# A change to a kernel

A Trainium2 kernel in Tile for eight cores. Each change is traced through the code before it is run; then its result is given, and at the end why.

## The inputs

From the reference program:

~~~python
kernel_name = 'mk_xattn_seq_d1_seqx_r4_0fcf36'
~~~

The reference program's inputs, by name, type and shape, before any split over the cores:

~~~text
x: bfloat16 [16, 256, 512]
ctx_2048: bfloat16 [16, 256, 512]
L0_xattn_Wq: bfloat16 [256, 256]
L0_xattn_Wk: bfloat16 [256, 256]
L0_xattn_Wv: bfloat16 [256, 256]
L0_xattn_Wo: bfloat16 [256, 256]
L0_xattn_ln_q_g: bfloat16 [256]
L0_xattn_ln_q_b: bfloat16 [256]
L0_xattn_ln_kv_g: bfloat16 [256]
L0_xattn_ln_kv_b: bfloat16 [256]
L0_xattn_ffn_ln_g: bfloat16 [256]
L0_xattn_ffn_ln_b: bfloat16 [256]
L0_xattn_W1: bfloat16 [256, 512]
L0_xattn_b1: bfloat16 [512]
L0_xattn_W2: bfloat16 [512, 256]
L0_xattn_b2: bfloat16 [256]
~~~

## The kernel

This version passes the check below.

~~~python
import math
import numpy as np
import ml_dtypes
import concourse.bass as bass
import concourse.tile as tile
from concourse import mybir
from concourse.libnrt import get_dma_mask_from_physical, logical_to_physical_core_id
BF = mybir.dt.bfloat16
F32 = mybir.dt.float32
I32 = mybir.dt.int32
ALU = mybir.AluOpType
ACT = mybir.ActivationFunctionType
AX = mybir.AxisListType
ET = mybir.EngineType
C, T, H, DH, NB = 256, 512, 16, 16, 2
EPS = 1e-5
SAFE_QK2 = 57600.0
def input_shard_spec():
    ax = ("core_a", "core_b", "hbm")
    return {"x": (ax, None, None), "ctx_2048": (ax, None, None)}
def _consts():
    pos = np.arange(T, dtype=np.float64)[:, None]
    div = np.exp(np.arange(0, C, 2, dtype=np.float64) * (-math.log(10000.0) / C))
    ang = pos * div
    pe = np.zeros((T, C))
    pe[:, 0::2] = np.sin(ang)
    pe[:, 1::2] = np.cos(ang)
    pe = pe.T.reshape(2, 128, T).transpose(1, 0, 2).reshape(128, 2 * T)
    ident = np.eye(128)
    mean = np.full((128, 128), 1.0 / C)
    ones = np.ones((128, 128))
    blk = np.zeros((128, 8))
    blk[np.arange(128), np.arange(128) // 16] = 1.0
    small = np.concatenate([ident, mean, ones, blk], axis=1)
    return pe.astype(ml_dtypes.bfloat16), small.astype(ml_dtypes.bfloat16), blk.astype(np.float32)
def kernel(tc: tile.TileContext, ins: dict, outs: list) -> None:
    nc = tc.nc
    W = {k.replace("L0_xattn_", ""): v for k, v in ins.items()}
    x_d, c_d, out_d = ins["x"], ins["ctx_2048"], outs[0]
    pe_np, small_np, mask_np = _consts()
    pe_d, small_d = nc.inline_tensor(pe_np, name="pe_tab"), nc.inline_tensor(small_np, name="small_tab")
    mask_d = nc.inline_tensor(mask_np, name="mask_tab")
    from contextlib import ExitStack
    with ExitStack() as es:
        pool = lambda name, bufs, **k: es.enter_context(tc.tile_pool(name=name, bufs=bufs, **k))
        cst = pool("cst", 1)
        wk = pool("wk", 2)
        pp = pool("pp", 10)
        psS = pool("psS", 3, space=bass.MemoryType.PSUM)
        psV = pool("psV", 1, space=bass.MemoryType.PSUM)
        psM = pool("psM", 1, space=bass.MemoryType.PSUM)
        pieces = [(0, 0, T), (1, 0, 256), (1, 256, 256)]
        land = [cst.tile([128, 8, 2 * n], BF, name=f"land{i}") for i, (_, _, n) in enumerate(pieces)]
        cc = es.enter_context(
            tc.collective(replica_groups=[list(range(8))], shared_outs=[l[:] for l in land], sems=3)
        )
        es.enter_context(tc.manual_schedule(engines={ET.Activation, ET.DVE, ET.PE, ET.Pool}))
        mm = nc.tensor.matmul
        V, G, A = nc.vector, nc.gpsimd, nc.scalar
        xr = [cst.tile([128, 2, T], BF, name=f"xr{b}") for b in range(NB)]
        cr = [cst.tile([128, 2, T], BF, name=f"cr{b}") for b in range(NB)]
        pe = cst.tile([128, 2, T], BF, name="pe")
        small = cst.tile([128, 392], BF, name="small")
        mask = cst.tile([128, 8], F32, name="mask")
        wqkv = cst.tile([128, 2, 3, C], BF, name="wqkv")
        vec = {}
        view = lambda d, b: d[b].rearrange("(k p) t -> p k t", p=128)
        ldw = lambda eng, i, n: eng.dma_start(out=wqkv[:, :, i, :], in_=W[n].rearrange("(k p) c -> p k c", p=128))
        def ldv(eng, n):
            k = 4 if n == "b1" else 2
            vec[n] = cst.tile([128, k], BF, name="v_" + n)
            eng.dma_start(out=vec[n][:], in_=W[n].rearrange("(k p) -> p k", p=128))
        nc.sync.dma_start(out=xr[0][:], in_=view(x_d, 0))
        A.dma_start(out=pe[:], in_=pe_d[:].rearrange("p (k t) -> p k t", k=2))
        nc.sync.dma_start(out=small[:], in_=small_d[:])
        A.dma_start(out=cr[0][:], in_=view(c_d, 0))
        ldw(nc.sync, 0, "Wq")
        ldv(A, "ln_q_g")
        ldw(nc.sync, 1, "Wk")
        for n in ("ln_kv_g", "ln_q_b"):
            ldv(G, n)
        G.dma_start(out=mask[:], in_=mask_d[:])
        ldw(nc.sync, 2, "Wv")
        nc.sync.dma_start(out=cr[1][:], in_=view(c_d, 1))
        nc.sync.dma_start(out=xr[1][:], in_=view(x_d, 1))
        wo = cst.tile([128, 2, C], BF, name="wo")
        w1 = cst.tile([128, 2, 2 * C], BF, name="w1")
        w2 = cst.tile([128, 4, C], BF, name="w2")
        A.preload_act_table_set("natural_log_exp_and_others")
        ident, meanm, ones, blk = (small[:, 0:128], small[:, 128:256], small[:, 256:384], small[:, 384:392])
        QM = [cst.tile([128, H, T], BF, name=f"QM{b}") for b in range(NB)]
        KA = [[cst.tile([128, T], BF, name=f"KA{b}{e}") for e in range(2)] for b in range(NB)]
        KB = [[cst.tile([128, T], BF, name=f"KB{b}{e}") for e in range(2)] for b in range(NB)]
        VA = [cst.tile([128, 4, H, 17], BF, name=f"VA{b}") for b in range(NB)]
        neghalf = cst.tile([128, 4], F32, name="neghalf")
        zero = cst.tile([128, T], BF, name="zero")
        V.memset(zero[:], 0.0)
        V.memset(neghalf[:], -0.5)
        V.memset(QM[0][:, 4:8, :], 0.0)
        for b in range(NB):
            G.memset(VA[b][:, :, :, 16:17], 1.0)
            for e in range(2):
                V.memset(KB[b][e][0:64, :], 1.0)
        zb = lambda n: zero[:].unsqueeze(1).to_broadcast([128, n, T])
        nc.sync.dma_start(out=QM[0][:, 8:16, :], in_=zb(8))
        nc.sync.dma_start(out=QM[1][:], in_=zb(16))
        nc.sync.dma_start(out=wo[:], in_=W["Wo"].rearrange("(k p) c -> p k c", p=128))
        nc.sync.dma_start(out=w1[:], in_=W["W1"].rearrange("(k p) c -> p k c", p=128))
        nc.sync.dma_start(out=w2[:], in_=W["W2"].rearrange("(k p) c -> p k c", p=128))
        for n in ("ln_kv_b", "ffn_ln_g", "ffn_ln_b", "b1", "b2"):
            ldv(G, n)
        def misc(shape, dt=F32, big=False):
            if big:
                return psS.tile(shape, dt, name="S")
            return psM.tile(shape, dt, name="M")
        wc = cst.tile([128, 2, 3, C], BF, name="wc")
        w1c = cst.tile([128, 2, 2 * C], BF, name="w1c")
        bq = cst.tile([128, 2], F32, name="bq")
        b1f = cst.tile([128, 4], F32, name="b1f")
        b2f = cst.tile([128, 2], F32, name="b2f")
        gf = cst.tile([128, 2], F32, name="gf")
        bqf = cst.tile([128, 2], F32, name="bqf")
        bvc = cst.tile([128, 2], BF, name="bvc")
        gkf = cst.tile([128, 2], F32, name="gkf")
        def matvec(ps, w, v, n):
            for m in range(n):
                for k in range(2):
                    mm(ps[:, m : m + 1], w[:, k, m * 128 : m * 128 + 128], v[:, k : k + 1], start=k == 0, stop=k == 1)
        def prep_w1():
            wg = wk.tile([128, 2, 2 * C], BF, name="wg1", bufs=1)
            for k in range(2):
                V.tensor_scalar(wg[:, k, :], w1[:, k], vec["ffn_ln_g"][:, k : k + 1], None, ALU.mult)
            yield
            ps = misc([128, T])
            for k in range(2):
                mm(ps[:], meanm, wg[:, k, :], start=k == 0, stop=k == 1)
            for k in range(2):
                V.tensor_tensor(w1c[:, k], wg[:, k, :], ps[:], ALU.subtract)
            yield
        def prep_bias():
            ps = misc([128, 8])
            matvec(ps[:, 0:2], wqkv[:, :, 2, :], vec["ln_kv_b"], 2)
            matvec(ps[:, 2:6], w1, vec["ffn_ln_b"], 4)
            V.tensor_copy(bvc[:], ps[:, 0:2])
            V.tensor_tensor(b1f[:], ps[:, 2:6], vec["b1"][:], ALU.add)
            V.tensor_copy(b2f[:], vec["b2"][:])
            yield
            ps = misc([128, 2])
            matvec(ps, wo, bvc, 2)
            V.tensor_tensor(bqf[:], ps[:], vec["ln_q_b"][:], ALU.add)
            yield
        def stat_mm(ps, xp, sq, n):
            for i, src in enumerate((xp, sq)):
                for t in range(n // 128):
                    for k in range(2):
                        mm(ps[:, i, t : t + 1], src[:, k, t * 128 : t * 128 + 128], meanm[:, 0:1], start=k == 0, stop=k == 1)
        def rstd(ps, n, act=False):
            nt = n // 128
            st = wk.tile([128, 2, 4], F32, name="st", bufs=4)
            V.tensor_copy(st[:, :, :nt], ps[:, :, :nt])
            nm2 = wk.tile([128, 4], F32, name="nm2")
            V.scalar_tensor_tensor(nm2[:, :nt], st[:, 0, :nt], -1.0, st[:, 0, :nt], ALU.mult, ALU.mult)
            ve = wk.tile([128, 4], F32, name="ve")
            V.scalar_tensor_tensor(ve[:, :nt], st[:, 1, :nt], EPS, nm2[:, :nt], ALU.add, ALU.add)
            rs = wk.tile([128, 4], F32, name="rs", bufs=4)
            if act:
                ln = wk.tile([128, 4], F32, name="ln")
                A.activation(ln[:, :nt], ve[:, :nt], ACT.Ln)
                A.activation(rs[:, :nt], ln[:, :nt], ACT.Exp, scale=-0.5)
            else:
                G.tensor_tensor(rs[:, :nt], ve[:, :nt], neghalf[:, :nt], ALU.pow)
            return st, rs
        def diag(col, n):
            dg = wk.tile([128, T], BF, name="dg")
            for t in range(n // 128):
                V.tensor_scalar(dg[:, t * 128 : t * 128 + 128], ident, col[:, t : t + 1], None, ALU.mult)
            return dg
        def proj(ps, i, e, src):
            for k in range(2):
                mm(ps, wc[:, k, i, e * 128 : e * 128 + 128], src[:, k, :], start=k == 0, stop=k == 1)
        rq = [cst.tile([128, 2, T], BF, name=f"rq{b}") for b in range(NB)]
        bcs = [cst.tile([128, 3, T], BF, name=f"bcs{b}") for b in range(NB)]
        qcs = [cst.tile([128, 2, T], BF, name=f"qc{b}") for b in range(NB)]
        cp = [cst.tile([128, 2, T], BF, name=f"cp{b}") for b in range(NB)]
        xp = [cst.tile([128, 2, T], BF, name=f"xp{b}") for b in range(NB)]
        prod = cst.tile([1, 2], F32, name="prod")
        flag = cst.tile([1, 1], I32, name="flag")
        st_x, rs_x, rs_c = {}, {}, {}
        def k_done(b, e):
            G.tensor_copy(KB[b][e][64:128, :], KA[b][e][64:128, :])
        def q_mask(b, e, qt, j, E=V):
            E.tensor_scalar(QM[b][:, 8 * e + j, :], qt, bq[:, e : e + 1], mask[:, j : j + 1], ALU.add, ALU.mult)
        def q_done(b, e, qt, js):
            V.tensor_scalar(qcs[b][:, e, :], qt, bq[:, e : e + 1], None, ALU.add)
            for j in js:
                nc.sync.dma_start(out=QM[b][16 * j : 16 * j + 16, 8 * e + j, :], in_=qcs[b][16 * j : 16 * j + 16, e, :])
        def job_k(b, e):
            ps = misc([128, T])
            proj(ps[:], 1, e, cp[b])
            V.tensor_tensor(KA[b][e][:], ps[:], bcs[b][:, 0, :], ALU.mult)
            k_done(b, e)
        def job_q(b, e):
            ps = misc([128, T])
            proj(ps[:], 0, e, xp[b])
            qt = wk.tile([128, T], BF, name="qt")
            V.tensor_tensor(qt[:], ps[:], bcs[b][:, 1, :], ALU.mult)
            q_done(b, e, qt[:], range(8))
        def job_v(b, tt):
            ps = misc([128, 2, C])
            for t in range(2):
                kt = tt * 2 + t
                for k in range(2):
                    mm(ps[:, t, :], cp[b][:, k, kt * 128 : kt * 128 + 128], wc[:, k, 2, :], start=k == 0, stop=k == 1)
            for t in range(2):
                kt = tt * 2 + t
                V.tensor_scalar(
                    VA[b][:, kt, :, 0:16], ps[:, t, :].rearrange("p (h d) -> p h d", h=H), rs_c[b][:, kt : kt + 1], None, ALU.mult
                )
        def job_bc(b, i, col):
            dg = diag(col, T)
            yield
            ps = misc([128, T])
            mm(ps[:], ones, dg[:], start=True, stop=True)
            V.tensor_copy(bcs[b][:, i, :], ps[:])
            yield
        def job_mr(b):
            mr = wk.tile([128, 4], F32, name="mr")
            V.tensor_tensor(mr[:], st_x[b][:, 0, :], rs_x[b][:], ALU.mult)
            yield from job_bc(b, 2, mr)
        def job_res(b):
            for k in range(2):
                G.tensor_tensor(rq[b][:, k, :], xp[b][:, k, :], bcs[b][:, 1, :], ALU.mult)
                G.tensor_tensor(rq[b][:, k, :], rq[b][:, k, :], bcs[b][:, 2, :], ALU.subtract)
            yield
            yield
            yield
            yield
            yield
            for k in range(2):
                V.tensor_scalar(rq[b][:, k, :], rq[b][:, k, :], gf[:, k : k + 1], bqf[:, k : k + 1], ALU.mult, ALU.add)
            yield
        sqq = {}
        def job_sq(b):
            sqq[b] = wk.tile([128, 2, 2, T], BF, name="sqq", bufs=1)
            E = V if b else G
            for e in range(2):
                E.tensor_tensor(sqq[b][:, 1, e], KA[b][e][:], KA[b][e][:], ALU.mult)
            E.tensor_tensor(sqq[b][:, 0], qcs[b][:], qcs[b][:], ALU.mult)
        def job_check(b):
            ps = misc([128, 2, 4, 2, 8])
            for i in range(2):
                for t in range(4):
                    for e in range(2):
                        mm(ps[:, i, t, e, :], sqq[b][:, i, e, t * 128 : t * 128 + 128], blk, start=True, stop=True)
            mx = wk.tile([128, 2], BF, name="mx")
            V.tensor_reduce(mx[:], ps[:].rearrange("p i t h e -> p i (t h e)"), AX.X, ALU.max)
            yield
            ps = misc([1, 2, 128])
            for i in range(2):
                mm(ps[:, i, :], mx[:, i : i + 1], ident, start=True, stop=True)
            m2 = wk.tile([1, 2], F32, name="m2")
            V.tensor_reduce(m2[:], ps[:], AX.X, ALU.max)
            V.tensor_tensor(prod[:, b : b + 1], m2[:, 0:1], m2[:, 1:2], ALU.mult)
            if b:
                mxp = wk.tile([1, 1], F32, name="mxp")
                V.tensor_reduce(mxp[:], prod[:], AX.X, ALU.max)
                V.tensor_scalar(flag[:], mxp[:], SAFE_QK2, None, ALU.is_gt)
            yield
        sq = [wk.tile([128, 2, T], BF, name="sq") for _ in range(2)]
        wg = wk.tile([128, 2, 3, C], BF, name="wg0", bufs=1)
        pa = psS.tile([128, 2, T], F32, name="S")
        pb = psS.tile([128, 2, T], F32, name="S")
        pc = psS.tile([128, 2, T], F32, name="S")
        qraw = wk.tile([128, T], BF, name="qraw", bufs=1)
        kraw = wk.tile([128, T], BF, name="kraw", bufs=1)
        def wgain(i, g, eng):
            for k in range(2):
                if eng == "act":
                    A.activation(wg[:, k, i, :], wqkv[:, k, i, :], ACT.Copy, scale=g[:, k : k + 1])
                else:
                    V.tensor_scalar(wg[:, k, i, :], wqkv[:, k, i, :], g[:, k : k + 1], None, ALU.mult)
        def wcentre(i, ps, part):
            for k in range(2):
                if part == 0:
                    mm(ps, meanm, wg[:, k, i, :], start=k == 0, stop=k == 1)
                else:
                    V.tensor_tensor(wc[:, k, i, :], wg[:, k, i, :], ps, ALU.subtract)
        pw = psV.tile([128, T], F32, name="pv")
        def warm(n):
            for _ in range(n):
                mm(pw[:], zero[:, 0:128], zero[:], start=True, stop=True)
        def diag2(col):
            dg = wk.tile([128, T], BF, name="dg")
            for t in range(4):
                o = dg[:, t * 128 : t * 128 + 128]
                if t < 2:
                    V.tensor_scalar(o, ident, col[:, t : t + 1], None, ALU.mult)
                else:
                    A.activation(o, ident, ACT.Copy, scale=col[:, t : t + 1])
            return dg
        warm(10)
        for k in range(2):
            V.tensor_tensor(xp[0][:, k], xr[0][:, k], pe[:, k], ALU.add)
        A.activation(sq[0][:, 0], xp[0][:, 0], ACT.Square)
        V.tensor_tensor(sq[0][:, 1], xp[0][:, 1], xp[0][:, 1], ALU.mult)
        for k in range(2):
            V.tensor_tensor(cp[0][:, k], cr[0][:, k], pe[:, k], ALU.add)
            A.activation(sq[1][:, k], cp[0][:, k], ACT.Square)
        V.tensor_copy(gkf[:], vec["ln_kv_g"][:])
        wgain(0, vec["ln_q_g"], "dve")
        pst = psM.tile([128, 2, 2, 4], F32, name="M")
        stat_mm(pst[:, 0], xp[0], sq[0], T)
        wcentre(0, pa[:, 0, 0:C], 0)
        warm(1)
        stat_mm(pst[:, 1], cp[0], sq[1], T)
        st_x[0], rs_x[0] = rstd(pst[:, 0], T, True)
        wgain(1, gkf, "act")
        wcentre(0, pa[:, 0, 0:C], 1)
        wcentre(1, pa[:, 1, 0:C], 0)
        dgx = diag2(rs_x[0])
        proj(pb[:, 0, :], 0, 0, xp[0])
        mm(pc[:, 0, :], ones, dgx[:], start=True, stop=True)
        warm(2)
        A.copy(qraw[:], pb[:, 0, :])
        _, rs_c[0] = rstd(pst[:, 1], T, True)
        wcentre(1, pa[:, 1, 0:C], 1)
        psb = psM.tile([128, 2], F32, name="M")
        matvec(psb, wqkv[:, :, 0, :], vec["ln_q_b"], 2)
        V.tensor_copy(bq[:], psb[:])
        proj(pb[:, 1, :], 1, 0, cp[0])
        qt0 = wk.tile([128, T], BF, name="qt")
        V.tensor_tensor(qt0[:], qraw[:], pc[:, 0, :], ALU.mult)
        dgc = diag2(rs_c[0])
        A.copy(kraw[:], pb[:, 1, :])
        warm(2)
        mm(pc[:, 1, :], ones, dgc[:], start=True, stop=True)
        warm(2)
        for j in range(2):
            q_mask(0, 0, qt0[:], j)
        for j in range(2, 4):
            q_mask(0, 0, qt0[:], j, G)
        for o in range(2):
            V.tensor_tensor(KA[0][0][:, o * 256 : o * 256 + 256], kraw[:, o * 256 : o * 256 + 256],
                            pc[:, 1, o * 256 : o * 256 + 256], ALU.mult)
        k_done(0, 0)
        wgain(2, gkf, "act")
        A.copy(bcs[0][:, 1, :], pc[:, 0, :])
        A.copy(bcs[0][:, 0, :], pc[:, 1, :])
        q_done(0, 0, qt0[:], range(4, 8))
        def ksel(b, h):
            return (KA if h % 8 < 4 else KB)[b][h // 8]
        def fill(b):
            for e in range(2):
                V.memset(KA[b][e][64:65, :], 1.0)
            for h in range(H):
                row = 64 if h % 8 < 4 else 0
                mt = wk.tile([128, 4, 128], BF, name="mt", bufs=1)
                V.memset(mt[:], 0.0)
                for t in range(4):
                    ps = psM.tile([128, T], F32, name="M")
                    mm(ps[:], QM[b][:, h, t * 128 : t * 128 + 128], ksel(b, h)[:], start=True, stop=True)
                    V.tensor_reduce(mt[:, t, row : row + 1], ps[:], AX.X, ALU.max, negate=True)
                ps = psM.tile([128, T], F32, name="M")
                for t in range(4):
                    mm(ps[:, t * 128 : t * 128 + 128], mt[:, t], ident, start=True, stop=True)
                V.tensor_tensor(QM[b][:, h, :], QM[b][:, h, :], ps[:], ALU.add)
        ctx = [cst.tile([128, n // 128, C], BF, name=f"ctx{i}") for i, (_, _, n) in enumerate(pieces)]
        class Unit:
            def __init__(self, piece, pair, kk):
                self.b, self.q0, self.nq = pieces[piece]
                self.piece, self.pair, self.kk = piece, pair, kk
                self.kpb = T // self.nq if self.nq in (128, 256) else 1
                self.ctx = ctx[piece]
            def tiles(self):
                for jj in range(2):
                    for m in range(self.kpb):
                        yield jj, 2 * self.pair + jj, self.kk * self.kpb + m, m * self.nq
            def qk(self, S=None):
                self.S = S if S is not None else psS.tile([128, 2, T], F32, name="S")
                for jj, h, kt, o in self.tiles():
                    mm(self.S[:, jj, o : o + self.nq], ksel(self.b, h)[:, kt * 128 : kt * 128 + 128],
                       QM[self.b][:, h, self.q0 : self.q0 + self.nq], start=True, stop=True)
            def ex(self):
                n = self.nq * self.kpb
                self.P = pp.tile([128, 2, T], BF, name="P")
                A.activation(self.P[:, :, :n], self.S[:, :, :n], ACT.Exp, scale=0.25)
            def pvm(self, state):
                ntq = self.nq // 128
                g = self.pair // 2
                first = self.pair % 2 == 0 and self.kk == 0
                if first:
                    state["pv"] = psV.tile([128, ntq, 4, 17], F32, name="pv")
                pv = state["pv"]
                for jj, h, kt, o in self.tiles():
                    for t in range(ntq):
                        mm(pv[:, t, h % 4, :], self.P[:, jj, o + t * 128 : o + t * 128 + 128], VA[self.b][:, kt, h, :],
                           start=first, stop=kt == 3, skip_group_check=True)
                        first = False
                if self.pair % 2 == 1 and self.kk == 4 // self.kpb - 1:
                    rc = wk.tile([128, 4, 4], F32, name="rc")
                    V.reciprocal(rc[:, :ntq], pv[:, :, :, 16])
                    V.tensor_tensor(
                        self.ctx[:, :, 64 * g : 64 * g + 64].rearrange("p t (j d) -> p t j d", j=4),
                        pv[:, :, :, 0:16],
                        rc[:, :ntq].unsqueeze(3).to_broadcast([128, ntq, 4, 16]),
                        ALU.mult,
                    )
        def units(piece):
            nq = pieces[piece][2]
            kpb = T // nq if nq in (128, 256) else 1
            return [Unit(piece, p, kk) for p in range(8) for kk in range(4 // kpb)]
        ob = [cst.tile([128, 2, n], BF, name=f"ob{i}") for i, (_, _, n) in enumerate(pieces)]
        hs = [cst.tile([128, 4, n], BF, name=f"hs{i}") for i, (_, _, n) in enumerate(pieces)]
        hp = [cst.tile([128, 4, n], F32, name=f"hp{i}") for i, (_, _, n) in enumerate(pieces[:2])]
        rr = [cst.tile([128, 2, n], BF, name=f"rr{i}") for i, (_, _, n) in enumerate(pieces)]
        cT = [cst.tile([128, 2, n], BF, name=f"cT{i}") for i, (_, _, n) in enumerate(pieces)]
        rz = [cst.tile([128, 2, n], BF, name=f"rz{i}") for i, (_, _, n) in enumerate(pieces)]
        rsr = {}
        def p_tr(i, ks=(0, 1), big=False):
            ntq = pieces[i][2] // 128
            tp = misc([128, 2, T], BF, big=big)
            for k in ks:
                for t in range(ntq):
                    nc.tensor.transpose(tp[:, k, t * 128 : t * 128 + 128], ctx[i][:, t, k * 128 : k * 128 + 128], ident)
            n = pieces[i][2]
            V.tensor_copy(cT[i][:, ks[0] : ks[-1] + 1, :], tp[:, ks[0] : ks[-1] + 1, :n])
        def p_wo(i, ms):
            b, q0, n = pieces[i]
            ps = misc([128, len(ms), n])
            for a, m in enumerate(ms):
                for k in range(2):
                    mm(ps[:, a, :], wo[:, k, m * 128 : m * 128 + 128], cT[i][:, k, :], start=k == 0, stop=k == 1)
            sl = slice(ms[0], ms[-1] + 1)
            V.tensor_tensor(rr[i][:, sl, :], ps[:], rq[b][:, sl, q0 : q0 + n], ALU.add)
        def p_sq(i):
            sq = wk.tile([128, 2, T], BF, name="sq")
            G.tensor_tensor(sq[:, :, : pieces[i][2]], rr[i][:], rr[i][:], ALU.mult)
            return sq
        def p_stat(i, sq):
            n = pieces[i][2]
            ps = misc([128, 2, 4])
            stat_mm(ps, rr[i], sq, n)
            rsr[i] = rstd(ps, n)[1]
        def p_bc(i):
            n = pieces[i][2]
            dg = diag(rsr[i], n)
            yield
            ps = misc([128, T])
            mm(ps[:, :n], ones, dg[:, :n], start=True, stop=True)
            bc = wk.tile([128, T], BF, name="bcr")
            V.tensor_copy(bc[:, :n], ps[:, :n])
            for k in range(2):
                V.tensor_tensor(rz[i][:, k, :], rr[i][:, k, :], bc[:, :n], ALU.mult)
            yield
        def w1_mm(ps, i, m):
            for k in range(2):
                mm(ps, w1c[:, k, m * 128 : m * 128 + 128], rz[i][:, k, :], start=k == 0, stop=k == 1)
        def p_w1(i, ms):
            n = pieces[i][2]
            ps = misc([128, len(ms), n])
            for a, m in enumerate(ms):
                w1_mm(ps[:, a, :], i, m)
            for a, m in enumerate(ms):
                V.tensor_scalar(hp[i][:, m, :], ps[:, a, :], b1f[:, m : m + 1], None, ALU.add)
        def gelu(i):
            A.activation(hs[i][:], hp[i][:], ACT.Gelu)
        def p_w2(i, ms, big=False):
            n = pieces[i][2]
            ps = misc([128, len(ms), n], big=big)
            for a, m in enumerate(ms):
                for k in range(4):
                    mm(ps[:, a, :], w2[:, k, m * 128 : m * 128 + 128], hs[i][:, k, :], start=k == 0, stop=k == 3)
            for a, m in enumerate(ms):
                V.scalar_tensor_tensor(ob[i][:, m, :], ps[:, a, :], b2f[:, m : m + 1], rr[i][:, m, :], ALU.add, ALU.add)
        def send(i):
            b, q0, n = pieces[i]
            dst = lambda k: out_d[:, k * 128 : k * 128 + 128, q0 : q0 + n].rearrange("(r b) p t -> b p r t", b=2)[b]
            for arm in tc.SwitchCoreId([ET.Pool, ET.SP], n=128):
                rank = arm.logical % 8
                to = logical_to_physical_core_id(arm.logical - rank, arm.node_id_4)
                me = int(arm) % 128
                if rank:
                    cc.remote_dma(
                        land[i][:, rank, :], ob[i][:].rearrange("p k t -> p (k t)"), remote_sem=cc.sems[i],
                        pid=to % 8, routing_id=arm.pa.rid, dma_engine_mask=get_dma_mask_from_physical(me, to),
                    )
                else:
                    cc.wait_entry_barrier(synchronizes=[land[i][:]])
                    tot = 0
                    for r in range(1, 8):
                        src = logical_to_physical_core_id(arm.logical + r, arm.node_id_4)
                        tot += bin(get_dma_mask_from_physical(src, to)).count("1")
                    cc.wait_inc(cc.sems[i], tot, acquire=[land[i][:]])
                    for k in range(2):
                        nc.sync.dma_start(out=dst(k)[:, 0], in_=ob[i][:, k, :])
                        nc.sync.dma_start(out=dst(k)[:, 1:8], in_=land[i][:, 1:8, k * n : k * n + n])
        U = units(0) + units(1) + units(2)
        n0, n1 = len(units(0)), len(units(0)) + len(units(1))
        at = {}
        def put(u, f):
            at.setdefault(u, []).append(f)
        def spread(us, make):
            box = []
            def go():
                if not box:
                    box.append(make())
                next(box[0])
            for u in us:
                put(u, go)
        def v0():
            psv = misc([128, C])
            wcentre(2, psv[:], 0)
            wcentre(2, psv[:], 1)
        sqs = {}
        def sq1(src, key):
            sqs[key] = wk.tile([128, 2, T], BF, name="sq")
            G.tensor_tensor(sqs[key][:], src[:], src[:], ALU.mult)
        def stat1(src, key):
            ps = misc([128, 2, 4])
            stat_mm(ps, src, sqs[key], T)
            return rstd(ps, T)
        def stat1c():
            rs_c[1] = stat1(cp[1], "c")[1]
        def stat1x():
            st_x[1], rs_x[1] = stat1(xp[1], "x")
        def add1(dst, src):
            V.tensor_tensor(dst[:], src[:], pe[:], ALU.add)
        put(0, v0)
        put(0, lambda: add1(cp[1], cr[1]))
        put(0, lambda: sq1(cp[1], "c"))
        put(1, lambda: job_v(0, 0))
        put(1, lambda: add1(xp[1], xr[1]))
        put(1, lambda: sq1(xp[1], "x"))
        put(2, lambda: job_v(0, 1))
        put(3, lambda: job_k(0, 1))
        put(4, lambda: job_q(0, 1))
        put(6, stat1c)
        put(8, stat1x)
        put(8, lambda: job_sq(0))
        spread((9, 11), lambda: job_bc(1, 0, rs_c[1]))
        spread((11, 12), lambda: job_bc(1, 1, rs_x[1]))
        put(13, lambda: job_k(1, 0))
        put(14, lambda: job_q(1, 0))
        put(15, lambda: job_k(1, 1))
        put(16, lambda: job_q(1, 1))
        put(17, lambda: job_sq(1))
        spread((17, 19), lambda: job_check(0))
        put(18, lambda: job_v(1, 0))
        spread((21, 23), lambda: job_check(1))
        put(22, lambda: job_v(1, 1))
        put(23, lambda: V.tensor_copy(gf[:], vec["ln_q_g"][:]))
        spread((23, 25), lambda: job_mr(0))
        spread((26, 28), prep_bias)
        spread((24, 27), prep_w1)
        spread((29, 31, 32, 33, 34, 35), lambda: job_res(0))
        spread((32, 34), lambda: job_mr(1))
        spread((35, 36, 37, 38, 39, 42), lambda: job_res(1))
        a = n0
        put(a + 2, lambda: p_tr(0))
        put(a + 4, lambda: p_wo(0, (0,)))
        put(a + 5, lambda: p_wo(0, (1,)))
        put(a + 5, lambda: sqs.__setitem__("r0", p_sq(0)))
        put(a + 9, lambda: p_stat(0, sqs["r0"]))
        spread((a + 11, a + 12), lambda: p_bc(0))
        for m in range(4):
            put(a + 14 + m, lambda m=m: p_w1(0, (m,)))
        a = n1
        put(a + 2, lambda: p_tr(1))
        put(a + 3, lambda: p_wo(1, (0, 1)))
        put(a + 3, lambda: sqs.__setitem__("r1", p_sq(1)))
        put(a + 5, lambda: p_stat(1, sqs["r1"]))
        spread((a + 7, a + 8), lambda: p_bc(1))
        put(a + 9, lambda: p_w1(1, (0, 1)))
        put(a + 10, lambda: p_w1(1, (2, 3)))
        def gelus():
            gelu(0)
            gelu(1)
            A.preload_act_table_set("natural_log_exp_and_others")
        put(a + 11, gelus)
        put(a + 12, lambda: p_w2(0, (0,)))
        put(a + 13, lambda: p_w2(0, (1,)))
        put(a + 13, lambda: send(0))
        U[0].qk()
        U[1].qk()
        state = {}
        done = 0
        for i, u in enumerate(U):
            u.ex()
            if i + 2 < len(U):
                U[i + 2].qk()
            lag = 4 if i < 8 else 1
            if i + 1 == n0:
                lag = 0
            while done <= i - lag:
                U[done].pvm(state)
                done += 1
            for f in at.get(i, ()):
                f()
            if i + 1 == n0:
                val = nc.values_load(flag[0:1, 0:1], engines=[ET.PE, ET.DVE, ET.Activation], min_val=0, max_val=1,
                                     skip_runtime_bounds_check_because="a comparison writes 0 or 1")
                with tc.If(val != 0):
                    fill(0)
                    st2 = {}
                    for w in units(0):
                        w.qk()
                        w.ex()
                        w.pvm(st2)
                    fill(1)
                    for w in U[n0 : n0 + 2]:
                        w.qk(w.S)
        p_tr(2, (0,))
        while done < len(U):
            U[done].pvm(state)
            done += 1
        p_tr(2, (1,))
        b, q0, n = pieces[2]
        ps = psS.tile([128, 2, n], F32, name="S")
        for m in range(2):
            for k in range(2):
                mm(ps[:, m, :], wo[:, k, m * 128 : m * 128 + 128], cT[2][:, k, :], start=k == 0, stop=k == 1)
        V.tensor_tensor(rr[2][:], ps[:], rq[b][:, :, q0 : q0 + n], ALU.add)
        sq2 = wk.tile([128, 2, T], BF, name="sq")
        V.tensor_tensor(sq2[:, :, :n], rr[2][:], rr[2][:], ALU.mult)
        ps = misc([128, 2, 4])
        stat_mm(ps, rr[2], sq2, n)
        _, rs = rstd(ps, n, True)
        dg = diag(rs, n)
        p_w2(1, (0, 1), True)
        send(1)
        pbc = misc([128, T])
        mm(pbc[:, :n], ones, dg[:, :n], start=True, stop=True)
        V.tensor_tensor(rz[2][:], rr[2][:], pbc[:, :n].unsqueeze(1).to_broadcast([128, 2, n]), ALU.mult)
        dum = wk.tile([128, 4], F32, name="dum")
        A.activation(dum[:], neghalf[:], ACT.Gelu)
        ph = [psS.tile([128, 2, T], F32, name="S") for _ in range(2)]
        po = psS.tile([128, 2, T], F32, name="S")
        hm = [ph[0][:, 0, :n], ph[0][:, 1, :n], ph[1][:, 0, :n], ph[1][:, 1, :n]]
        for m in range(4):
            w1_mm(hm[m], 2, m)
            A.activation(hs[2][:, m, :], hm[m], ACT.Gelu, bias=b1f[:, m : m + 1])
        for k in range(4):
            for m in range(2):
                mm(po[:, m, :n], w2[:, k, m * 128 : m * 128 + 128], hs[2][:, k, :], start=k == 0, stop=k == 3)
        for m in range(2):
            V.scalar_tensor_tensor(ob[2][:, m, :], po[:, m, :n], b2f[:, m : m + 1], rr[2][:, m, :], ALU.add, ALU.add)
        send(2)
~~~

## The check

Each version is built for the chip and then run in the instruction-level simulator with its race detector on. The run must end, and the outputs must be finite and agree with the reference within bounds. A version can fail by a data race, a semaphore race, a deadlock, NaN or inf, wrong values, a read of memory that it has not written, or a refusal by the build. The simulator fills memory that was never written with NaN and refuses most reads of bytes that still belong to an earlier tile. Tile gives a tile its slot at its first write; tiles of one tag take their slots in the order in which the code first writes them, while other ready work may be reordered; a deadlock over slots is found when the kernel is built.

## Change 1, to the kernel above

~~~diff
--- before.py
+++ after.py
@@ -271,8 +271,8 @@
         pa = psS.tile([128, 2, T], F32, name="S")
         pb = psS.tile([128, 2, T], F32, name="S")
         pc = psS.tile([128, 2, T], F32, name="S")
-        qraw = wk.tile([128, T], BF, name="qraw", bufs=1)
-        kraw = wk.tile([128, T], BF, name="kraw", bufs=1)
+        qraw = wk.tile([128, 2, T], BF, name="qraw", bufs=1)
+        kraw = wk.tile([128, 2, T], BF, name="kraw", bufs=1)
         def wgain(i, g, eng):
             for k in range(2):
                 if eng == "act":
@@ -311,7 +311,6 @@
         pst = psM.tile([128, 2, 2, 4], F32, name="M")
         stat_mm(pst[:, 0], xp[0], sq[0], T)
         wcentre(0, pa[:, 0, 0:C], 0)
-        warm(1)
         stat_mm(pst[:, 1], cp[0], sq[1], T)
         st_x[0], rs_x[0] = rstd(pst[:, 0], T, True)
         wgain(1, gkf, "act")
@@ -320,33 +319,37 @@
         dgx = diag2(rs_x[0])
         proj(pb[:, 0, :], 0, 0, xp[0])
         mm(pc[:, 0, :], ones, dgx[:], start=True, stop=True)
-        warm(2)
-        A.copy(qraw[:], pb[:, 0, :])
+        pq1 = psV.tile([128, T], F32, name="pv")
+        proj(pq1[:], 0, 1, xp[0])
+        A.copy(qraw[:, 0, :], pb[:, 0, :])
         _, rs_c[0] = rstd(pst[:, 1], T, True)
         wcentre(1, pa[:, 1, 0:C], 1)
         psb = psM.tile([128, 2], F32, name="M")
         matvec(psb, wqkv[:, :, 0, :], vec["ln_q_b"], 2)
         V.tensor_copy(bq[:], psb[:])
         proj(pb[:, 1, :], 1, 0, cp[0])
+        pk1 = psM.tile([128, T], F32, name="M")
+        proj(pk1[:], 1, 1, cp[0])
         qt0 = wk.tile([128, T], BF, name="qt")
-        V.tensor_tensor(qt0[:], qraw[:], pc[:, 0, :], ALU.mult)
+        V.tensor_tensor(qt0[:], qraw[:, 0, :], pc[:, 0, :], ALU.mult)
         dgc = diag2(rs_c[0])
-        A.copy(kraw[:], pb[:, 1, :])
-        warm(2)
+        A.copy(kraw[:, 0, :], pb[:, 1, :])
         mm(pc[:, 1, :], ones, dgc[:], start=True, stop=True)
-        warm(2)
         for j in range(2):
             q_mask(0, 0, qt0[:], j)
         for j in range(2, 4):
             q_mask(0, 0, qt0[:], j, G)
         for o in range(2):
-            V.tensor_tensor(KA[0][0][:, o * 256 : o * 256 + 256], kraw[:, o * 256 : o * 256 + 256],
+            V.tensor_tensor(KA[0][0][:, o * 256 : o * 256 + 256], kraw[:, 0, o * 256 : o * 256 + 256],
                             pc[:, 1, o * 256 : o * 256 + 256], ALU.mult)
+        wgain(2, gkf, "act")
+        A.copy(qraw[:, 1, :], pq1[:])
+        A.copy(kraw[:, 1, :], pk1[:])
         k_done(0, 0)
-        wgain(2, gkf, "act")
         A.copy(bcs[0][:, 1, :], pc[:, 0, :])
         A.copy(bcs[0][:, 0, :], pc[:, 1, :])
         q_done(0, 0, qt0[:], range(4, 8))
+        G.tensor_tensor(cp[1][:], cr[1][:], pe[:], ALU.add)
         def ksel(b, h):
             return (KA if h % 8 < 4 else KB)[b][h // 8]
         def fill(b):
@@ -411,7 +414,7 @@
             return [Unit(piece, p, kk) for p in range(8) for kk in range(4 // kpb)]
         ob = [cst.tile([128, 2, n], BF, name=f"ob{i}") for i, (_, _, n) in enumerate(pieces)]
         hs = [cst.tile([128, 4, n], BF, name=f"hs{i}") for i, (_, _, n) in enumerate(pieces)]
-        hp = [cst.tile([128, 4, n], F32, name=f"hp{i}") for i, (_, _, n) in enumerate(pieces[:2])]
+        hp = [cst.tile([128, 4, n], F32, name=f"hp{i}") for i, (_, _, n) in enumerate(pieces[:1])]
         rr = [cst.tile([128, 2, n], BF, name=f"rr{i}") for i, (_, _, n) in enumerate(pieces)]
         cT = [cst.tile([128, 2, n], BF, name=f"cT{i}") for i, (_, _, n) in enumerate(pieces)]
         rz = [cst.tile([128, 2, n], BF, name=f"rz{i}") for i, (_, _, n) in enumerate(pieces)]
@@ -434,7 +437,7 @@
             V.tensor_tensor(rr[i][:, sl, :], ps[:], rq[b][:, sl, q0 : q0 + n], ALU.add)
         def p_sq(i):
             sq = wk.tile([128, 2, T], BF, name="sq")
-            G.tensor_tensor(sq[:, :, : pieces[i][2]], rr[i][:], rr[i][:], ALU.mult)
+            V.tensor_tensor(sq[:, :, : pieces[i][2]], rr[i][:], rr[i][:], ALU.mult)
             return sq
         def p_stat(i, sq):
             n = pieces[i][2]
@@ -523,63 +526,63 @@
             rs_c[1] = stat1(cp[1], "c")[1]
         def stat1x():
             st_x[1], rs_x[1] = stat1(xp[1], "x")
-        def add1(dst, src):
-            V.tensor_tensor(dst[:], src[:], pe[:], ALU.add)
+        def x1():
+            V.tensor_tensor(xp[1][:], xr[1][:], pe[:], ALU.add)
+            sqs["x"] = wk.tile([128, 2, T], BF, name="sq")
+            V.tensor_tensor(sqs["x"][:], xp[1][:], xp[1][:], ALU.mult)
+        def k01():
+            V.tensor_tensor(KA[0][1][:], kraw[:, 1, :], bcs[0][:, 0, :], ALU.mult)
+            k_done(0, 1)
+            qt = wk.tile([128, T], BF, name="qt")
+            V.tensor_tensor(qt[:], qraw[:, 1, :], bcs[0][:, 1, :], ALU.mult)
+            q_done(0, 1, qt[:], range(8))
         put(0, v0)
-        put(0, lambda: add1(cp[1], cr[1]))
-        put(0, lambda: sq1(cp[1], "c"))
         put(1, lambda: job_v(0, 0))
-        put(1, lambda: add1(xp[1], xr[1]))
-        put(1, lambda: sq1(xp[1], "x"))
-        put(2, lambda: job_v(0, 1))
-        put(3, lambda: job_k(0, 1))
-        put(4, lambda: job_q(0, 1))
-        put(6, stat1c)
-        put(8, stat1x)
+        put(1, lambda: sq1(cp[1], "c"))
+        put(2, x1)
+        put(3, lambda: job_v(0, 1))
+        put(3, k01)
+        put(5, stat1c)
+        put(6, stat1x)
+        spread((7, 8), lambda: job_bc(1, 0, rs_c[1]))
         put(8, lambda: job_sq(0))
-        spread((9, 11), lambda: job_bc(1, 0, rs_c[1]))
-        spread((11, 12), lambda: job_bc(1, 1, rs_x[1]))
-        put(13, lambda: job_k(1, 0))
+        spread((9, 10), lambda: job_bc(1, 1, rs_x[1]))
+        put(12, lambda: job_k(1, 0))
         put(14, lambda: job_q(1, 0))
-        put(15, lambda: job_k(1, 1))
-        put(16, lambda: job_q(1, 1))
-        put(17, lambda: job_sq(1))
-        spread((17, 19), lambda: job_check(0))
-        put(18, lambda: job_v(1, 0))
-        spread((21, 23), lambda: job_check(1))
-        put(22, lambda: job_v(1, 1))
+        put(16, lambda: job_k(1, 1))
+        put(18, lambda: job_q(1, 1))
+        put(19, lambda: job_sq(1))
+        spread((19, 20), lambda: job_check(0))
+        spread((22, 23), lambda: job_check(1))
+        put(25, lambda: job_v(1, 0))
+        put(27, lambda: job_v(1, 1))
         put(23, lambda: V.tensor_copy(gf[:], vec["ln_q_g"][:]))
-        spread((23, 25), lambda: job_mr(0))
-        spread((26, 28), prep_bias)
-        spread((24, 27), prep_w1)
-        spread((29, 31, 32, 33, 34, 35), lambda: job_res(0))
-        spread((32, 34), lambda: job_mr(1))
-        spread((35, 36, 37, 38, 39, 42), lambda: job_res(1))
+        spread((27, 29), lambda: job_mr(0))
+        spread((30, 31), prep_bias)
+        spread((29, 33), prep_w1)
+        spread((30, 31, 32, 33, 34, 35), lambda: job_res(0))
+        spread((32, 35), lambda: job_mr(1))
+        spread((36, 37, 38, 39, 40, 43), lambda: job_res(1))
         a = n0
-        put(a + 2, lambda: p_tr(0))
-        put(a + 4, lambda: p_wo(0, (0,)))
-        put(a + 5, lambda: p_wo(0, (1,)))
-        put(a + 5, lambda: sqs.__setitem__("r0", p_sq(0)))
-        put(a + 9, lambda: p_stat(0, sqs["r0"]))
-        spread((a + 11, a + 12), lambda: p_bc(0))
+        put(a + 5, lambda: p_tr(0))
+        put(a + 7, lambda: p_wo(0, (0,)))
+        put(a + 9, lambda: p_wo(0, (1,)))
+        put(a + 10, lambda: sqs.__setitem__("r0", p_sq(0)))
+        put(a + 11, lambda: p_stat(0, sqs["r0"]))
+        spread((a + 13, a + 14), lambda: p_bc(0))
         for m in range(4):
-            put(a + 14 + m, lambda m=m: p_w1(0, (m,)))
+            put(a + 16 + 2 * m - (m == 3), lambda m=m: p_w1(0, (m,)))
         a = n1
-        put(a + 2, lambda: p_tr(1))
-        put(a + 3, lambda: p_wo(1, (0, 1)))
-        put(a + 3, lambda: sqs.__setitem__("r1", p_sq(1)))
-        put(a + 5, lambda: p_stat(1, sqs["r1"]))
-        spread((a + 7, a + 8), lambda: p_bc(1))
-        put(a + 9, lambda: p_w1(1, (0, 1)))
-        put(a + 10, lambda: p_w1(1, (2, 3)))
-        def gelus():
-            gelu(0)
-            gelu(1)
-            A.preload_act_table_set("natural_log_exp_and_others")
-        put(a + 11, gelus)
-        put(a + 12, lambda: p_w2(0, (0,)))
-        put(a + 13, lambda: p_w2(0, (1,)))
-        put(a + 13, lambda: send(0))
+        put(a + 6, lambda: gelu(0))
+        put(a + 6, lambda: A.preload_act_table_set("natural_log_exp_and_others"))
+        put(a + 7, lambda: p_w2(0, (0,)))
+        put(a + 7, lambda: p_w2(0, (1,)))
+        put(a + 8, lambda: send(0))
+        put(a + 8, lambda: p_tr(1))
+        put(a + 9, lambda: p_wo(1, (0, 1)))
+        put(a + 10, lambda: sqs.__setitem__("r1", p_sq(1)))
+        put(a + 11, lambda: p_stat(1, sqs["r1"]))
+        spread((a + 13, a + 14), lambda: p_bc(1))
         U[0].qk()
         U[1].qk()
         state = {}
@@ -609,39 +612,45 @@
                     fill(1)
                     for w in U[n0 : n0 + 2]:
                         w.qk(w.S)
+        A.preload_act_table_set("gelu_and_others")
+        b, q0, n = pieces[2]
         p_tr(2, (0,))
         while done < len(U):
             U[done].pvm(state)
             done += 1
+        def ffn1(i):
+            ph = [psS.tile([128, 2, T], F32, name="S") for _ in range(2)]
+            for m in range(4):
+                o = ph[m // 2][:, m % 2, :n]
+                w1_mm(o, i, m)
+                A.activation(hs[i][:, m, :], o, ACT.Gelu, bias=b1f[:, m : m + 1])
+        def ffn2(i):
+            po = psS.tile([128, 2, T], F32, name="S")
+            for k in range(4):
+                for m in range(2):
+                    mm(po[:, m, :n], w2[:, k, m * 128 : m * 128 + 128], hs[i][:, k, :], start=k == 0, stop=k == 3)
+            return po
+        def ffn3(i, po):
+            for m in range(2):
+                V.scalar_tensor_tensor(ob[i][:, m, :], po[:, m, :n], b2f[:, m : m + 1], rr[i][:, m, :], ALU.add, ALU.add)
+        ffn1(1)
         p_tr(2, (1,))
-        b, q0, n = pieces[2]
-        ps = psS.tile([128, 2, n], F32, name="S")
+        ps = misc([128, 2, n])
         for m in range(2):
             for k in range(2):
                 mm(ps[:, m, :], wo[:, k, m * 128 : m * 128 + 128], cT[2][:, k, :], start=k == 0, stop=k == 1)
         V.tensor_tensor(rr[2][:], ps[:], rq[b][:, :, q0 : q0 + n], ALU.add)
-        sq2 = wk.tile([128, 2, T], BF, name="sq")
-        V.tensor_tensor(sq2[:, :, :n], rr[2][:], rr[2][:], ALU.mult)
+        sq2 = p_sq(2)
+        po = ffn2(1)
         ps = misc([128, 2, 4])
         stat_mm(ps, rr[2], sq2, n)
-        _, rs = rstd(ps, n, True)
+        _, rs = rstd(ps, n)
+        ffn3(1, po)
         dg = diag(rs, n)
-        p_w2(1, (0, 1), True)
         send(1)
         pbc = misc([128, T])
         mm(pbc[:, :n], ones, dg[:, :n], start=True, stop=True)
         V.tensor_tensor(rz[2][:], rr[2][:], pbc[:, :n].unsqueeze(1).to_broadcast([128, 2, n]), ALU.mult)
-        dum = wk.tile([128, 4], F32, name="dum")
-        A.activation(dum[:], neghalf[:], ACT.Gelu)
-        ph = [psS.tile([128, 2, T], F32, name="S") for _ in range(2)]
-        po = psS.tile([128, 2, T], F32, name="S")
-        hm = [ph[0][:, 0, :n], ph[0][:, 1, :n], ph[1][:, 0, :n], ph[1][:, 1, :n]]
-        for m in range(4):
-            w1_mm(hm[m], 2, m)
-            A.activation(hs[2][:, m, :], hm[m], ACT.Gelu, bias=b1f[:, m : m + 1])
-        for k in range(4):
-            for m in range(2):
-                mm(po[:, m, :n], w2[:, k, m * 128 : m * 128 + 128], hs[2][:, k, :], start=k == 0, stop=k == 3)
-        for m in range(2):
-            V.scalar_tensor_tensor(ob[2][:, m, :], po[:, m, :n], b2f[:, m : m + 1], rr[2][:, m, :], ALU.add, ALU.add)
+        ffn1(2)
+        ffn3(2, ffn2(2))
         send(2)
~~~

### Trace

1. The diff, in order.
- `qraw` and `kraw` grow from [128, T] to [128, 2, T] bf16, each +1 KiB per partition. The later `warm` calls go.
- `pq1` (psV, tag "pv") and `pk1` (psM, tag "M") take the e=1 projections of batch 0. `A.copy` moves them to `qraw[:, 1]` and `kraw[:, 1]`.
- `wgain(2, ...)` moves ahead of `k_done`. Pool now writes `cp[1]` before the unit loop.
- `hp` shrinks to piece 0 and frees 4 KiB. `p_sq` moves from Pool to Vector.
- `k01` replaces `job_k(0, 1)` and `job_q(0, 1)`; `x1` replaces the Vector add and Pool square of x. Most `put`/`spread` positions change.
- The tail gets a Gelu table preload, `ffn1/ffn2/ffn3` over "S" tiles for pieces 1 and 2, and `rstd(ps, n)` without `act`. The order of `send` stays 0, 1, 2.

2. Slot of `pq1`. psV has one slot, held first by `pw`. Is there a `warm` after the first write of `pq1`? Only `warm(10)` remains, and it comes earlier on PE. The next holder is `state["pv"]`, written when i=4, where `done <= i - lag` first admits unit 0. The last read of `pq1` is `A.copy(qraw[:, 1, :], pq1[:])`, ahead of every `ex` on Activation. PE waits for that copy, and the copy needs only the finished `proj` plus Activation work that does not look at units. No cycle exists. Stale written bits in the bank are cleared by `start=first` over 128 output partitions.

3. Slot of `pk1`. The M order is `pst`, `psb`, `pk1`, then the tile of `v0`. `psb` needs the Vector copies inside both `rstd` calls, which are emitted earlier. `pk1` needs `V.tensor_copy(bq[:], psb[:])`, also earlier. That copy sits behind `wcentre(1, ..., 1)`, whose PSUM input PE wrote before. After `pk1`, PE runs `mm(pc[:, 1, :], ones, dgc[:])`; `dgc` needs Vector and Activation work that asks nothing of later PE work. The chain runs one way.

4. Do the weights exist for the two new projections? `proj(pq1[:], 0, 1, xp[0])` reads `wc[:, k, 0, 128:256]`; `wcentre(0, ..., 1)` writes all C columns before it. `proj(pk1[:], 1, 1, cp[0])` follows `wcentre(1, ..., 1)`. Both outputs are 512 fp32, one bank, which the Trainium skill's PSUM page gives as the limit for one matmul.

5. `k01` at unit 3 reads `kraw[:, 1]`, `qraw[:, 1]` and `bcs[0][:, 0:2]`, all written by Activation before `U[0].qk()`. Its scales match: row 0 of `bcs` came from `pc[:, 1]` (rs_c), row 1 from `pc[:, 0]` (rs_x). It writes `KA[0][1]`, the upper half of `KB[0][1]`, `qcs[0][:, 1]`, and eight DMA pieces of QM heads 8 to 15. Those heads start at unit 16, whose `qk` is emitted when i=14. `job_sq(0)` at 8 reads finished names. An extra bf16 rounding of the projection is small and matches the e=0 path.

6. `cp[1]` and the "sq" tag (2 slots). Pool adds `cr[1]` and `pe`, both SBUF, legal there. First writes run sq[0], sq[1], c (unit 1), x (unit 2), r0 (42), r1 (58), sq2. The readers of each slot's previous holder are stat matmuls emitted before: c is read at 5, x at 6. It closes.

7. V tiles. `job_v(0, 1)` moved from 2 to 3. With lag 4, unit 2 (kt=2) meets PV when i=6. VA[1] is complete at 27, and unit 32 meets PV at i=33.

8. Batch 1 preparation. `rs_c[1]` is set at 5 and used from 7; `rs_x[1]` is set at 6 and used from 9. The `bcs[1]` rows finish at 8 and 10; K and Q jobs follow at 12, 14, 16, 18. Unit 32 is scored at i=30. Good.

9. Could `sqq` (one slot) lock? At 19, `job_sq(1)` on Vector is emitted ahead of the `job_check(0)` matmuls that last read `sqq[0]`. Vector therefore waits for later-emitted PE work. That PE work needs the M slot, last read by Vector in `job_q(1, 1)` at 18, ahead of the waiting instruction. It also needs PV of unit 18 and `qk` of unit 21. The pv slot was released by the division at i=16, and S slots are freed by Activation. No PE step there needs Vector work from beyond the stall, so it resolves.

10. Bias and residual. `job_mr(0)` ends at 29, and `job_res(0)` starts at 30 with `bcs[0][:, 2]`. It has six yields, so its Vector part runs at 35; `bqf` is written at 31 and `gf` at 23. At 35 `job_mr(1)` writes `bcs[1][:, 2]`; `job_res(1)` starts at 36 and ends at 43. `p_wo(0)` is at 39 and 41, `p_wo(1)` at 57. `prep_w1` spans the `tc.If` at 31 with `wg1`, a separate single tag that nothing in the branch touches; `w1c` is ready at 33, used from 48.

11. Piece 0 tail: p_stat 43, p_bc 45/46, p_w1 at 48, 50, 52, 53, gelu at 54, p_w2 at 55, send at 56. `hp[0]` is complete when `gelu(0)` reads it. No use of `hp[1]` remains. "rs" and "st" have four slots: for the fifth, sixth and seventh holders the slots of batch-0 x, batch-0 ctx and batch-1 ctx are free, whose readers end by 29, 3 and 27.

12. Pool work after `send(0)`. Pool now runs two `pow` calls behind the switch at 56. Rank 0 may stall there until peers deliver. Peers reach their `send(0)` from their own work, without rank 0's `pow`; the printed lines give no return edge. Each semaphore in `cc.sems` is still used by one send.

13. Tail slots. After U[61..63], S tiles go ph(1)[0], ph(1)[1], po(1), ph(2)[0], ph(2)[1], po(2). `po(1)` is read by `ffn3(1, po)` on Vector before `rz[2]`, so `po(2)` gets its slot. `ffn1(1)` needs `rz[1]` from 62. The closure `n` is 256, right for pieces 1 and 2. M tiles go transposes, wo product, stats, `pbc`, each read before the next. The wo groups in one bank run one after the other. In `ffn2` the k-outer order opens two groups, but `po[:, 0]` and `po[:, 1]` are different banks.

14. Activation tables. After `preload_act_table_set("gelu_and_others")` only Gelu runs; the Trainium skill's ScalarE page names that set with gelu as anchor. The final `rstd` uses Pool's `pow` on SBUF.

15. SBUF falls by about 2 KiB. The riskiest new access is the reuse of psV by `pq1`, closed by `A.copy(qraw[:, 1, :], pq1[:])` standing before the first `ex`; next is Pool work behind `send(0)`, which has no edge back to peers. No fault was found, so the forecast is a pass.

Verdict before the run: it passes the check (chance of passing: 84 in 100).

### Result

The version passed the check.

## Why change 1 passed

A near version deadlocked:

~~~text
concourse.bass_interp.DeadlockException: Deadlock detected!
Tile pv_296 (needed by I-297, InstMatmult from kernel.py::180) is waiting for a slot of tag 'pv' (without tag= or offset=, a tile's tag is its name) of pool 'psV' (bufs=1); all of that tag's slots are held by pv_215.
If the tiles on a line above must be live at the same time, raise bufs= for their tag or give some of them another tag.
Core 0, ins I-298, InstMatmult from kernel.py::180 deadlocked waiting for instruction I-297, InstMatmult from kernel.py::180 to start in instruction I-298
[cut]
~~~

From that version to this one:

~~~diff
--- before.py
+++ after.py
@@ -336,5 +336,4 @@
         A.copy(kraw[:, 0, :], pb[:, 1, :])
         mm(pc[:, 1, :], ones, dgc[:], start=True, stop=True)
-        warm(2)
         for j in range(2):
             q_mask(0, 0, qt0[:], j)
~~~

The change could most easily have broken in the single slot of `psV`. `pw` takes it, and every `warm` matmul writes `pw`. The change adds `pq1` under the same tag, so the first matmul of `proj(pq1[:], 0, 1, xp[0])` must wait until every access to `pw` is done.

PE is under `tc.manual_schedule`, so its matmuls stay in code order. Here only `warm(10)` remains, and it stands before `pq1`, so the slot comes free.

The near version differs by one line: a `warm(2)` after `mm(pc[:, 1, :], ones, dgc[:], ...)`. That writes `pw` again, later on PE than the `pq1` projection. The projection waits for `pw` to be released, and the release waits for matmuls behind the projection.

The message says this: `pv_296`, needed by I-297, waits for tag `pv` of `psV (bufs=1)`, held by `pv_215`. The message names no variables; from the code, `pv_296` is likely `pq1` and `pv_215` likely `pw`. I-298, blocked on I-297, is likely the projection's second matmul.

The deciding rule, from the code's `bufs=1` and the message, is that a tile's later accesses keep its slot. In the starting kernel the next `pv` tile, `state["pv"]`, came after all `warm` calls.

On a chip. No chip run of this version is shown, and a pass in the simulator leaves that open.

The trace in hindsight. The forecast was right. Step 2 decided it: "Only `warm(10)` remains, and it comes earlier on PE", which is the very line order that the near version broke. Step 15 credits that access to the `A.copy` before the first `ex`; that copy protects the handover from `pq1` to `state["pv"]`, while the removal of the later `warm` calls protects the one from `pw`.

Step 12 is false at "Rank 0 may stall there until peers deliver": `cc.wait_inc` here only declares the count and holds no engine, and the readers of `land` that wait are DMAs on `nc.sync`, not Pool. Its doubt about Pool work behind `send(0)` is settled by the pass for the simulator. The slot orders in steps 3, 9 and 13 also built without a deadlock.

To carry over. When a new tile takes a tag with `bufs=1` on an engine kept in code order, check that no access to the earlier tile of that tag, filler matmuls included, stands after the new tile's first write on that engine or depends on work behind that write.
